# A change to a kernel

A Trainium2 kernel in raw Bass. Each change is traced through the code before it is run; then its result is given, and at the end why.

## The inputs

The reference program's inputs, by name, type and shape:

~~~text
L0_attn_hidden_states: float32 [16, 256, 128]
L0_attn_Wq: float32 [128, 128]
L0_attn_bq: float32 [128]
L0_attn_Wk: float32 [128, 128]
L0_attn_bk: float32 [128]
L0_attn_Wv: float32 [128, 128]
L0_attn_bv: float32 [128]
L0_attn_Wfq: float32 [128, 128]
L0_attn_bfq: float32 [128]
L0_attn_Wfk: float32 [128, 128]
L0_attn_bfk: float32 [128]
L0_ffn_norm_scale: float32 [128]
L0_ffn_gate_w: float32 [32, 128]
L0_ffn_gate_b: float32 [32]
L0_ffn_w1: float32 [32, 256, 128]
L0_ffn_b1: float32 [32, 256]
L0_ffn_w2: float32 [32, 128, 128]
L0_ffn_b2: float32 [32, 128]
~~~

## The kernel

This version passes the check below. Parts that the changes do not touch are left out, as marked.

~~~python
from contextlib import ExitStack
import concourse.bass as bass
from concourse import mybir
P = 128
H = 128
NTOK = 4096
NTILE = NTOK // P
NCHUNK = 2
CT = NTILE // NCHUNK
NE = 32
TOPK = 4
PAIRS = CT * TOPK
GT = 4
# ... lines 14 to 16 left out
GW = GT * H
SLOTS = ST * P
NB = CT // 2
NHEAD = 16
# ... lines 21 to 23 left out
NPHASE = 2 * NCHUNK
NRG = CT // GT
# ... lines 26 to 32 left out
CTA = 10
COMB_B = 2
CTB = 4
DENSE = 1
ROUTED = (CT, CT, CT - DENSE, CT - DENSE)
SUMMED = [TOPK * sum(ROUTED[:ph]) for ph in range(NPHASE + 1)]
TD = CT - DENSE
# ... lines 40 to 42 left out
XBUF = 4
# ... lines 44 to 52 left out
X_AXIS = mybir.AxisListType.X
# ... lines 54 to 69 left out
def build(nc, x, wq, bq, wk, bk, wvT, bv, wfqT, bfq, wfkT, bfk,
          nscale, gwT, gate_b, w12T, b1, b2, out, xs, ys):
    with ExitStack() as ctx:
        def sb(name, shape, dt=F32):
            return ctx.enter_context(nc.sbuf_tensor(name, shape, dt))
        def sem(name):
            return ctx.enter_context(nc.semaphore(name))
        X = sb("X", [P, NTILE * H])
        U = sb("U", [P, CT * H])
        planes = sb("planes", [P, NTILE * 2 * H], U16)
        W = sb("W", [P, NE * EW])
        YG = sb("YG", [P, PAIRS, H])
        xP = sb("xP", [P, XBUF, 2 * GW], U16)
        xT = sb("xT", [P, 2, GW])
        lin = sb("lin", [P, 2, GW])
        swish = sb("swish", [P, 2, GW])
        hid = sb("hid", [P, 2, GW])
        hidT = sb("hidT", [P, 2, GW])
# ... lines 88 to 94 stand in the diff
        before = sb("before", [P, P], BF16)
        ones = sb("ones", [P, P], BF16)
        parts_on = sb("parts_on", [96, P], BF16)
        expert_no = sb("expert_no", [P, NE], BF16)
# ... lines 99 to 103 left out
        headcol = sb("headcol", [P, NHEAD])
        scale_col = sb("scale_col", [P, 1])
        gw = sb("gw", [P, NE])
        gb_f = sb("gb_f", [96, NE])
        gb_r = swish[0:96, 0, 2 * H:2 * H + NE]
        gb_p = sb("gb_p", [96, NE], BF16)
        b1_f = sb("b1_f", [96, 2 * H])
        b1_r = swish[0:96, 0, 0:2 * H]
        b1_p = sb("b1_p", [96, 2 * H], BF16)
        b1_3 = sb("b1_3", [3, NE * 2 * H], BF16)
        b2_s = sb("b2_s", [P, H])
        wq_s = sb("wq_s", [P, H])
        wk_s = sb("wk_s", [P, H])
        wfq_s = sb("wfq_s", [P, H])
        wfk_s = sb("wfk_s", [P, H])
        bqk_s = sb("bqk_s", [P, 2])
        qkvW = sb("qkvW", [P, 3 * H])
        abias_f = sb("abias_f", [96, 3 * H])
        abias_r = swish[0:96, 1, 0:3 * H]
# ... lines 123 to 132 left out
        tT = xT
        top = sb("top", [P, CT * 8])
        topi = sb("topi", [P, CT * 8], U32)
        chosen = sb("chosen", [P, NCHUNK * PAIRS * NE], BF16)
        place = sb("place", [P, PAIRS * NE])
# ... lines 138 to 140 left out
        tsum = sb("tsum", [P, NRG * NE], BF16)
# ... lines 142 to 147 left out
        base = sb("base", [P, NE])
        pos = sb("pos", [P, PAIRS], I32)
        pos_a = sb("pos_a", [P, PAIRS], I32)
        pos_b = sb("pos_b", [P, PAIRS], I32)
        row = sb("row", [P, NCHUNK * PAIRS], I32)
        dlog = sb("dlog", [P, PAIRS])
        elog = sb("elog", [P, PAIRS])
        esum = sb("esum", [P, CT])
        erec = sb("erec", [P, CT])
        wtop = sb("wtop", [P, NCHUNK * PAIRS])
        arow = lin
        aT = hidT[:, 0].rearrange("p (s n) -> p s n", s=2)
        nmax = sb("nmax", [P, 2, 4])
        esm = swish[:].rearrange("p s (a h) -> p s a h", a=4)
        ssum = sb("ssum", [P, 2, 4])
# ... lines 163 to 170 stand in the diff
        diag = xP[:, 0:2, :].bitcast(F32)[:, :, 0:DW]
        PS = ctx.enter_context(nc.psum_tensor("PS", [P, 8, 512], F32))
        TP = [PS[:, 0, :], PS[:, 1, :]]
        H1 = [PS[:, 2:4, :].rearrange("p a n -> p (a n)"), PS[:, 4:6, :].rearrange("p a n -> p (a n)")]
        HT = [PS[:, 0, :], PS[:, 6, :]]
        YP = [PS[:, 7, :], PS[:, 1, :]]
        LOG = [PS[:, 2, 0:GT * NE], PS[:, 5, 0:GT * NE]]
        RANK = PS[:, 3, :]
        CNT = PS[0:NE, 4, 0:1]
        SPAN = PS[0:NE, 4, 2:3]
# ... lines 181 to 187 stand in the diff
        KV = PS[:, 6, 0:H + 2]
        CTX = PS[:, 7, 0:2 * KVW].rearrange("p (a n) -> p a n", a=2)
        x_loaded = [sem(f"x_loaded{g}") for g in range(NRG)]
        x_rest_loaded = sem("x_rest_loaded")
        router_loaded = sem("router_loaded")
        b_loaded = sem("b_loaded")
        attn_loaded = sem("attn_loaded")
        w_loaded = sem("w_loaded")
        zero_ready = sem("zero_ready")
# ... lines 197 to 205 left out
        norm_ready = sem("norm_ready")
        u_done = sem("u_done")
        u2_done = sem("u2_done")
# ... lines 209 to 214 stand in the diff
        b2_added = sem("b2_added")
        uT_done = sem("uT_done")
        tT_done = sem("tT_done")
# ... lines 218 to 233 left out
        turned = sem("turned")
        xT_ready = sem("xT_ready")
        xT_half_ready = sem("xT_half_ready")
# ... lines 237 to 243 stand in the diff
        dhid_ready = sem("dhid_ready")
        diag_ready = sem("diag_ready")
        dturned = sem("dturned")
# ... lines 247 to 260 left out
        combined = sem("combined")
# ... lines 262 to 285 left out
        xs_v = [a.bitcast(U16).rearrange("(g r) n -> g r n", r=GW) for a in xs]
        ys_v = [a.rearrange("(g p q) h -> g p (q h)", p=P, q=GT) for a in ys]
        ZN = 8 * H
        zero = YG[:, 0:8, :].rearrange("p (o a) h -> p o (a h)", o=1)
        ZW = PAIRS // 2 * H
        NZ = SLOTS * H // (P * ZW)
        assert NZ * P * ZW == SLOTS * H
        NROUTER, NB12, NATTN, NW = 3, 3 + TOPK, 7 + 3, 1
        NCONST = 20
        def w1_pair(k):
            return W[:, bass.ds(k * (2 * EW), 2 * EW)].rearrange("p (e n) -> p e n", n=EW)[:, :, 0:2 * H]
        def joined(r, q0, q1):
            return xT[:, r, q0 * P:q1 * P].bitcast(U16).rearrange("p (q n w) -> p w q n", q=q1 - q0, w=2)
        def halves_of(b, q0, q1):
            return xP[:, b, :].rearrange("p (w n q) -> p w q n", q=GT, w=2)[:, :, q0:q1]
# ... lines 301 to 312 left out
        def _(sp):
            for g in range(NRG):
                t = slice(g * GT, (g + 1) * GT)
                sp.dma_start(X[:, g * GW:(g + 1) * GW].rearrange("p (t h) -> p t h", h=H), x_v[0][:, t])\
                    .then_inc(x_loaded[g], 16)
            sp.dma_start(scale_col[:], nscale).then_inc(router_loaded, 16)
            sp.dma_start(gw[:], gwT).then_inc(router_loaded, 16)
            sp.dma_start(gb_f[:], gate_b.partition_broadcast(96)).then_inc(router_loaded, 16)
            for r in range(3):
                sp.dma_start(b1_f[NE * r:NE * r + NE, :], b1).then_inc(b_loaded, 16)
            for k in range(TOPK):
                sp.dma_start(b2_s[NE * k:NE * k + NE, :], b2).then_inc(b_loaded, 16)
            sp.wait_ge(zero_ready, 1)
            for c in range(NCHUNK):
                for z in range(NZ):
                    sp.dma_start(xs[c].rearrange("(z p a) h -> z p (a h)", z=NZ, p=P)[z]
                                 .rearrange("p (o n) -> p o n", n=ZN), zero.broadcast_to([P, ZW // ZN, ZN]))\
                        .then_inc(filled[c], 16)
                if c == 0:
                    for d in range(1, NCHUNK):
                        sp.dma_start(X[:, d * CT * H:(d + 1) * CT * H].rearrange("p (t h) -> p t h", h=H),
                                     x_v[d]).then_inc(x_rest_loaded, 16)
                    sp.dma_start(W[:], w12T).then_inc(w_loaded, 16)
                    for dst, src in ((wq_s, wq), (wk_s, wk), (wfq_s, wfqT), (wfk_s, wfkT)):
                        sp.dma_start(dst[:], src).then_inc(attn_loaded, 16)
                    sp.dma_start(qkvW[:, 2 * H:3 * H], wvT).then_inc(attn_loaded, 16)
                    sp.dma_start(bqk_s[:, 0:1], bq).then_inc(attn_loaded, 16)
                    sp.dma_start(bqk_s[:, 1:2], bk).then_inc(attn_loaded, 16)
                    for n, src in enumerate((bfq, bfk, bv)):
                        sp.dma_start(abias_f[:, n * H:(n + 1) * H], src.partition_broadcast(96)).then_inc(attn_loaded, 16)
                    sp.wait_ge(bias_ready, 2)
# ... lines 344 to 349 stand in the diff
                    wait_count(sp, xT_half_ready, k + (f * NGF + c * NG - XBUF + 1))
                    sp.dma_start_transpose(xP[:, b, :].rearrange("p (w n) -> p w n", w=2),
                                           xs_v[c][bass.ds(k, 1)].rearrange("g r n -> (g r) n"))\
                        .then_inc(xrow_loaded[b], 16)
                def store(c, k, r):
                    if isinstance(k, int) and k >= GROUPS[f]:
                        return
                    sp.wait_ge(yrow_ready, k + (f * NGF + c * NG + 1))
                    sp.dma_start(ys_v[c][bass.ds(k, 1)].rearrange("g p n -> (g p) n"), yrow[:, r, :])\
                        .then_inc(yrow_stored[r], 16)
                lead = STORE_LAG + 2
                for c in range(NCHUNK):
# ... lines 362 to 364 left out
                    sp.wait_ge(scattered[c], 16 * TOPK * (ROUTED[c] + f * ROUTED[NCHUNK + c]))
# ... lines 366 to 369 left out
                    with sp.Fori(0, (NG - lead) // XBUF) as i:
# ... lines 371 to 377 left out
            for c in range(NCHUNK):
                for g in range(NCG):
                    first, stop = g * CG, min((g + 1) * CG, TD)
                    if c and g == NCG - 1:
                        stop -= 1
                    sp.wait_ge(b2_added, NCHUNK + c + 1)
                    sp.wait_ge(combined, SUMMED[NCHUNK + c] + TOPK * stop)
                    t = c * CT + first
                    sp.dma_start(out_v[c * NCG + g][:, 0:stop - first],
                                 X[:, t * H:(t + stop - first) * H].rearrange("p (t h) -> p t h", h=H)).then_inc(out_stored, 16)
                    if c and g == NCG - 2:
                        sp.wait_ge(dense_added, 1)
                        for d in range(NCHUNK):
                            t = d * CT + TD
                            sp.dma_start(out_v[t // CG][:, t % CG], X[:, t * H:(t + 1) * H]).then_inc(out_stored, 16)
            sp.wait_ge(combined, SUMMED[NPHASE])
            t = CT + TD - 1
            sp.dma_start(out_v[t // CG][:, t % CG], X[:, t * H:(t + 1) * H]).then_inc(out_stored, 16)
            sp.wait_ge(out_stored, 16 * (NCHUNK * NCG + NCHUNK + 1))
        @block.gpsimd
        def _(pool):
            made = [0]
            def step(ins):
                made[0] += 1
                ins.then_inc(const_step, 1)
            g = nc.gpsimd
            g.memset(YG[:, 0:8, :], 0.0).then_inc(zero_ready, 1)
            step(g.memset(ident[:], 0.0))
            step(g.memset(before[:], 1.0))
            step(g.memset(centre[:], -1.0 / H))
            step(g.memset(overH[:], 1.0 / H))
            step(g.memset(ends[:], 1.0))
            step(g.memset(starts128[:], 128.0))
            step(g.memset(headblock[:], 1.0))
            step(g.memset(headcol[:], 1.0))
# ... lines 413 to 428 left out
            step(g.affine_select(out=headcol[:], in_=headcol[:], compare_op=ALU.is_ge, fill=0.0,
# ... lines 430 to 433 left out
            step(g.affine_select(out=headcol[:], in_=headcol[:], compare_op=ALU.is_ge, fill=0.0,
# ... lines 435 to 437 left out
            for q in range(NRG):
                ch = chosen[:, q * GT * TOPK * NE:(q + 1) * GT * TOPK * NE].rearrange("p (t k e) -> p t k e", k=TOPK, e=NE)
# ... lines 440 to 443 left out
                with nc.allow_low_precision(reason="sums of at most one 1, then of at most four"):
# ... lines 445 to 448 left out
                    if q < NRG - 1:
# ... lines 450 to 469 left out
            def keep_to_front(i):
                if 20 <= i < 32 and (i - 20) % 3 == 0:
                    pool.wait_ge(mask_ready, NRG + (i - 20) // 3 + 1)
# ... lines 473 to 475 left out
                    pool.wait_ge(based, 2 * NCHUNK)
                elif i == 35:
                    pool.wait_ge(fold_done, 1)
# ... lines 479 to 485 stand in the diff
                    pool.wait_ge(b2_added, 1)
            def keep_to_attention(c, i):
                ph = NCHUNK + c
# ... lines 489 to 493 left out
                elif i == 47 or i == 49:
                    pool.wait_ge(logits_done, ph * NRG + (i - 45) // 2)
                elif 53 <= i < 53 + 2 * NRG and i % 2:
                    pool.wait_ge(mask_ready, ph * NRG + (i - 51) // 2)
                elif i == 61:
# ... lines 499 to 505 stand in the diff
                keep_to_b2(i)
                if i > 25 and i % 2:
                    pool.wait_ge(dhid_ready, (i - 21) // 2)
            def scatter(ph):
# ... lines 510 to 513 left out
                for t in range(ROUTED[ph]):
                    if t % GT == 0:
                        pool.wait_ge(planes_ready, NRG * ph + t // GT + 1)
# ... lines 517 to 520 left out
                    for k in range(TOPK):
# ... lines 522 to 527 left out
                        i = c * PAIRS + t * TOPK + k
# ... lines 529 to 532 left out
            def gather(ph):
# ... lines 534 to 539 left out
                for t in range(ROUTED[ph]):
                    if ph and t % CG == 0:
                        pool.wait_ge(combined, SUMMED[ph - 1] + TOPK * min(t + CG, ROUTED[ph - 1]))
                    wait_count(pool, gathered[t % 2], 16 * TOPK * tiles_gathered(ph, t))
                    for k in range(TOPK):
# ... lines 545 to 550 left out
                        i = c * PAIRS + t * TOPK + k
# ... lines 552 to 554 left out
                        ).then_inc(last_gathered if ph == NPHASE - 1 and (t, k) == (TD - 1, TOPK - 1)
# ... lines 556 to 562 left out
        def _(act):
# ... lines 564 to 567 left out
            def route(ph, n):
# ... lines 569 to 571 left out
                wait_count(act, uT_done, NRG * ph)
                wait_count(act, planes_ready, NRG * ph)
# ... lines 574 to 579 left out
                if ph == 0:
                    act.wait_ge(router_loaded, 16 * NROUTER)
                for q in range(NRG):
# ... lines 583 to 588 left out
                    a.activation(tT[:, q % 2, :], TP[q % 2], ACT.Copy, scale=scale_col[:, 0:1]).then_inc(tT_done, 1)
                    if q == 0:
                        rows(GT, CT // 2)
                if ph >= NCHUNK:
                    act.wait_ge(scattered[c], 16 * PAIRS * (ph // NCHUNK))
                for q in range(NRG):
# ... lines 595 to 598 left out
                    a.activation(hid[:, q % 2, :], U[:, q * GW:(q + 1) * GW], ACT.Copy, bias=1.0).then_inc(lifted, 1)
# ... lines 600 to 614 left out
            def experts(f):
                g0 = f * NGF
                def copy_y(n, r, m, c=0):
# ... lines 618 to 620 left out
                    a.activation(yrow[:, r, 0:tiles * H], YP[r][:, 0:tiles * H], ACT.Copy).then_inc(yrow_ready, counts)
# ... lines 622 to 627 left out
                def copy_hid(n, r):
                    tiles, counts = group(f, n)
                    act.wait_ge(turned, n + (g0 + counts))
                    a.activation(hidT[:, r, 0:tiles * P], HT[r][:, 0:tiles * P], ACT.Copy).then_inc(hidT_ready, counts)
                def join(n, r, b, rounds):
                    act.wait_ge(xrow_loaded[b], (rounds + (g0 // XBUF + 1)) * 16)
                    a.activation(joined(r, GT // 2, GT), halves_of(b, GT // 2, GT), ACT.Copy).then_inc(xT_half_ready, 1)
# ... lines 635 to 672 left out
            def attention(c, n):
# ... lines 674 to 676 left out
                def norm_rows(k, s):
                    wait_count(act, qkv_turned, k + (a0 - 1))
                    for i in range(2):
                        t = k * 2 + i
                        a.activation(arow[:, s, i * H:(i + 1) * H], X[:, bass.ds((t + c * CT) * H, H)], ACT.Identity,
                                     scale=rs[:, bass.ds(t, 1)], bias=nshift[:, bass.ds(t, 1)]).then_inc(arow_ready, 1)
                def step(k, r, m):
# ... lines 684 to 686 left out
                    if live(k, 0, NB):
                        act.wait_ge(qkv_turned, k + (a0 + 1))
                        a.activation(aT[:, r, :], PS[:, 0, 0:2 * H], ACT.Copy).then_inc(aT_ready, 1)
                    if live(k, 2, NB):
                        act.wait_ge(qkv_turned, k + (a0 + 1))
                        wait_count(act, ctx_kv_done, k + (b0 - 2))
                        a.activation(qT[:, r, :], PS[:, 1, 0:2 * H], ACT.Copy).then_inc(qT_ready, 1)
                    if live(k, 1, NB):
                        act.wait_ge(nmax_ready, k + n0)
                        wait_count(act, ctx_kv_done, k + (b0 - 2))
                        for i in range(4):
                            a.activation(esm[:, s, i, :], PS[:, 2 + 2 * s + i // 2, (i % 2) * H:(i % 2 + 1) * H], ACT.Exp,
                                         bias=nmax[:, s, i:i + 1], accum_out=ssum[:, s, i:i + 1]).then_inc(esm_ready, 1)
                    if c == 0 and live(k, 1, NB):
                        act.wait_ge(srec_ready, k + n0)
                        for i in range(2):
                            a.activation(vext[:, s, i, 0:H], PS[:, 2 + 2 * s + i, 2 * H:3 * H], ACT.Copy,
# ... lines 704 to 708 left out
            def shifted_w1(k, r, m):
                act.wait_ge(shift_done, k + 1)
                a.activation(w1_pair(k), TP[r].rearrange("p (e n) -> p e n", e=2), ACT.Copy).then_inc(w_ready, 1)
            sweep(act, 0, NE // 2, 0, shifted_w1)
# ... lines 713 to 721 stand in the diff
            for c in range(NCHUNK):
                attention(c, NCHUNK + 2 * c)
                route(NCHUNK + c, NCHUNK + 2 * c + 1)
            experts(1)
            add_b2(1)
            def dense_step(e, r):
# ... lines 728 to 734 left out
                if live(e, 2, NE):
                    act.wait_ge(dturned, e - 1)
                    wait_count(act, dy_done, e - 3)
                    a.activation(dhidT[:, r, :], DHT[r], ACT.Copy).then_inc(dhidT_ready, 1)
                if live(e, 0, NE):
                    wait_count(act, dturned, e - 1)
# ... lines 741 to 747 stand in the diff
            v = nc.vector
            linked = [0]
            def link(ins):
                linked[0] += 1
                ins.then_inc(chain, 1)
                dve.wait_ge(chain, linked[0])
            def stats(t, c):
                v.bn_stats(st[:, bass.ds(t * 6, 6)], X[:, bass.ds(t * H, H)]).then_inc(stats_done[c], 1)
            def normalise(c, done, n, rows):
# ... lines 757 to 761 left out
                link(v.tensor_tensor(var[:], s6[:, 2, :], s6[:, 5, :], ALU.add))
                link(v.scalar_tensor_tensor(dif[:], dif[:], 0.25, dif[:], ALU.mult, ALU.mult))
                link(v.scalar_tensor_tensor(var[:], var[:], 1.0 / H, dif[:], ALU.mult, ALU.add))
                link(v.tensor_scalar(vq[:, 0:CT], var[:], EPS, None, ALU.add))
                v.scalar_tensor_tensor(vq[:, CT:2 * CT], vq[:, 0:CT], EPS, var[:], ALU.mult, ALU.add)\
                    .then_inc(var_ready, 1)
                dve.wait_ge(std_ready, n + 1)
                link(v.reciprocal(rs[:], vq[:]))
                v.scalar_tensor_tensor(nshift[:], sum2[:], -0.5, rs[:, rows], ALU.mult, ALU.mult)\
                    .then_inc(norm_ready, 1)
            def route(ph, n, between=None):
                c = ph % NCHUNK
                normalise(c, 1 if ph < NCHUNK else 3, n, slice(CT, 2 * CT))
                link(v.tensor_scalar(bscale[:], rs[:, 0:CT], 0.5, 1.0, ALU.mult, ALU.add))
                v.scalar_tensor_tensor(bshift[:], sum2[:], -0.25, rs[:, 0:CT], ALU.mult, ALU.mult).then_inc(res_ready, 1)
                dve.wait_ge(norm_ready, n + 1)
                wait_count(dve, uT_done, NRG * ph)
                wait_count(dve, planes_ready, NRG * ph)
                for t in VECTOR_TILES:
                    i = (c * CT + t) * H
                    v.tensor_scalar(U[:, t * H:(t + 1) * H], X[:, i:i + H], rs[:, CT + t:CT + t + 1], nshift[:, t:t + 1],
                                    ALU.mult, ALU.add).then_inc(u2_done, 1)
                if between:
                    between()
                if ph == 0:
                    dve.wait_ge(router_loaded, 16 * NROUTER)
                    split(gb_f, gb_r, gb_p)
                    dve.wait_ge(const_step, NCONST)
                link(v.tensor_copy(EXPERT, expert_no[:]))
                for q in range(NRG):
                    Q = ph * NRG + q
# ... lines 793 to 816 left out
                    with nc.allow_low_precision(reason="sums of at most one 1, then of at most four"):
# ... lines 818 to 823 left out
                        if q < NRG - 1:
                            dve.wait_ge(mask_ready, Q + 1)
                            v.tensor_reduce(tsum[:, q * NE:(q + 1) * NE], m.rearrange("p (t e) -> p e t", e=NE),
                                            X_AXIS, ALU.add).then_inc(tsum_ready, 1)
                t8 = top[:].rearrange("p (t k) -> p t k", k=8)
                tk = [P, CT, TOPK]
                v.tensor_tensor(dlog[:].rearrange("p (t k) -> p t k", k=TOPK), t8[:, :, 0:TOPK],
                                t8[:, :, 0:1].broadcast_to(tk), ALU.subtract).then_inc(dlog_ready, 1)
# ... lines 832 to 834 left out
                with nc.allow_low_precision(reason="integers up to 16"):
                    v.tensor_reduce(ntiles[:], over[:], X_AXIS, ALU.add).then_inc(ntiles_ready, 1)
# ... lines 837 to 845 left out
                def slots(first, stop):
# ... lines 847 to 849 left out
                    pl = place[:, first * TOPK * NE:stop * TOPK * NE]
# ... lines 851 to 856 left out
                def slots_to_rows(first, stop):
# ... lines 858 to 862 left out
                    v.scalar_tensor_tensor(row[:, c * PAIRS + first * TOPK:c * PAIRS + stop * TOPK], pos_b[:, pr],
                                           float(1 - P), pos_a[:, pr], ALU.mult, ALU.add).then_inc(rows_ready, stop - first)
# ... lines 865 to 907 left out
            class Combine:
                def __init__(self, t, r, m, c, f):
                    self.t, self.r, self.m, self.c, self.f, self.ph = t, r, m, c, f, f * NCHUNK + c
                def add(self, j):
# ... lines 912 to 914 left out
                    else:
                        dve.wait_ge(combined, t * TOPK + (base + j))
                    xt = X[:, bass.ds(t * H + self.c * CT * H, H)]
                    v.scalar_tensor_tensor(xt, YG[:, bass.ds(t * TOPK + j, 1), :].rearrange("p o h -> p (o h)"),
                                           wtop[:, bass.ds(t * TOPK + (self.c * PAIRS + j), 1)], xt,
                                           ALU.mult, ALU.add).then_inc(combined, 1)
                def stats(self):
                    dve.wait_ge(combined, self.t * TOPK + (SUMMED[self.ph] + TOPK))
                    stats(self.t + self.c * CT, self.c)
            def experts(f):
# ... lines 925 to 928 left out
                def step(k, r, at, i=0, adding=None):
# ... lines 930 to 937 left out
                    if works:
                        dve.wait_ge(swish_ready, k + (g0 + counts - 1))
                        v.tensor_scalar(lin[:, s, :].rearrange("p (q f) -> p q f", q=GT)[:, 0:tiles], h1[:, 1, 0:tiles],
                                        1 - LIMIT, 1 + LIMIT, ALU.max, ALU.min).then_inc(lin_ready, counts)
                    add(1)
                    if works:
                        n = slice(0, tiles * H)
                        dve.wait_ge(lin_ready, k + (g0 + counts - 1))
                        v.scalar_tensor_tensor(hid[:, s, n], swish[:, s, n], cap[:, 0:1], lin[:, s, n], ALU.min, ALU.mult)\
# ... lines 947 to 957 left out
                if f == 0:
                    dve.wait_ge(cap_ready, 2)
                    dve.wait_ge(b2_added, NCHUNK)
# ... lines 961 to 969 left out
                with dve.Fori(0, CTA // 2 - 1) as i:
                    for j in range(4):
                        step(i * 4 + (COMB_A + j), j % 2, COMB_A + j, i, Combine(i * 2 + j // 2, j // 2, i, 0, f) if j % 2 else None)
                for k in range(COMB_A + 2 * CTA - 4, NGF + 1):
                    t = (k - COMB_A) // 2
                    step(k, k % 2, k, 0, Combine(t, t % 2, t // 2, 0, f) if k % 2 and t < CTA else None)
            def combine(ph, first, stop):
                c = ph % NCHUNK
# ... lines 978 to 985 stand in the diff
                    n = len(tiles)
                    ending = ph == NPHASE - 1 and t0 == TD - 1
                    for t in tiles:
                        dve.wait_ge(gathered[t % 2], 16 * (TOPK * (tiles_gathered(ph, t) + 1) - ending))
                    if t0 > first:
                        dve.wait_ge(combined, done - TOPK * 2)
                    for k in range(TOPK):
                        for t in tiles:
                            if k:
                                dve.wait_ge(combined, done + n * (k - 1) + t - t0 + 1)
                            if ending and k == TOPK - 1:
                                dve.wait_ge(last_gathered, 16)
                            xt = X[:, (c * CT + t) * H:(c * CT + t + 1) * H]
                            part = xt if ph == NCHUNK else PS[:, bank, t % GT * H:(t % GT + 1) * H]
                            w = c * PAIRS + t * TOPK + k
                            v.scalar_tensor_tensor(part if k < TOPK - 1 else xt, YG[:, t * TOPK + k, :], wtop[:, w:w + 1],
                                                   part if k else xt, ALU.mult, ALU.add).then_inc(combined, 1)
                    done += n * TOPK
                    if ph < NCHUNK:
                        for t in tiles:
                            dve.wait_ge(combined, done - n + t - t0 + 1)
                            stats(c * CT + t, c)
            def attention(c, n):
                n0, a0, b0 = c * NB, c * (NB + 2), c * (NB + 1)
                normalise(c, 2, n, slice(0, CT))
                def step(k, r):
# ... lines 1012 to 1018 left out
                    if live(k, 1, NB):
                        dve.wait_ge(qkv_turned, k + (a0 + 1))
                        v.tensor_reduce(nmax[:, s, :].rearrange("p (a b) -> p a b", a=2),
                                        PS[:, 2 + 2 * s:4 + 2 * s, 0:2 * H].rearrange("p a (b h) -> p a b h", b=2),
                                        X_AXIS, ALU.max, negate=True).then_inc(nmax_ready, 1)
                    add(0)
                    if live(k, 3, NB):
# ... lines 1026 to 1029 left out
                        v.tensor_tensor(CTX[:, :, 0:H].rearrange("p a (h d) -> p a h d", d=HD),
                                        CTX[:, :, 0:H].rearrange("p a (h d) -> p a h d", d=HD),
                                        drec[:].rearrange("p a (h o) -> p a h o", o=1).broadcast_to([P, 2, NHEAD, HD]),
                                        ALU.mult).then_inc(ctxs_ready, 1)
# ... lines 1034 to 1041 left out
                    if live(k, 1, NB):
# ... lines 1043 to 1046 left out
                        if c:
                            dve.wait_ge(srec_ready, k + n0)
                            v.tensor_tensor(vext[:, s, :, 0:H], PS[:, 2 + 2 * s:4 + 2 * s, 2 * H:3 * H],
                                            vext[:, s, :, H:H + 1].broadcast_to([P, 2, H]), ALU.mult)\
                                .then_inc(v_copied, 2)
                    if live(k, 2, NB):
                        dve.wait_ge(ctx_kv_done, k + (b0 - 1))
                        v.tensor_tensor(kvd[:, r, 0:H], KV[:, 0:H], headblock[:], ALU.mult).then_inc(kvd_ready, 1)
                        v.tensor_tensor(kvd[:, r, H:KVW], headcol[:], KV[:, H:H + 1].broadcast_to([P, NHEAD]),
                                        ALU.mult).then_inc(kvd_ready, 1)
# ... lines 1057 to 1067 left out
            link(v.memset(parts_on[:], 0.0))
            for r in range(3):
                link(v.memset(parts_on[NE * r:NE * r + 1, :], 1.0))
            for s in range(2):
                link(v.memset(vext[:, s, :, H:H + 2], 1.0))
            for c in range(NCHUNK):
# ... lines 1074 to 1083 left out
                if c == 0:
                    dve.wait_ge(b_loaded, 16 * NB12)
                    link(v.tensor_scalar(b1_f[:, H:2 * H], b1_f[:, H:2 * H], 1.0, None, ALU.add))
                    split(b1_f, b1_r, b1_p)
                    link(v.tensor_tensor(centre[:], centre[:], ident[:], ALU.add))
                    v.tensor_scalar(centre[:], centre[:], scale_col[:, 0:1], None, ALU.mult).then_inc(centre_ready, 1)
            dve.wait_ge(fold_done, 1)
            dve.wait_ge(attn_loaded, 16 * NATTN)
            v.tensor_copy(qkvW[:, 0:2 * H], PS[:, 6, 0:2 * H]).then_inc(fold_copied, 1)
            v.tensor_tensor(abias_f[:, 0:2 * H], abias_f[:, 0:2 * H], PS[0:96, 7, 0:2 * H], ALU.add).then_inc(fold_copied, 1)
            dve.wait_ge(fold_copied, 2)
            split(abias_f, abias_r, abias_p)
            def weigh_b2(f):
# ... lines 1097 to 1124 stand in the diff
                def step(e, r):
                    dve.wait_ge(dswish_ready, e + 1)
                    wait_count(dve, dhid_ready, e - 1)
                    v.tensor_scalar(dlin[:, r, :].rearrange("p (c f) -> p c f", f=H),
                                    DH1[r].rearrange("p (c g f) -> p g c f", g=2, f=H)[:, 1],
                                    1 - LIMIT, 1 + LIMIT, ALU.max, ALU.min).then_inc(dlin_ready, 1)
                    dve.wait_ge(dlin_ready, e + 1)
                    wait_count(dve, dturned, e - 1)
                    v.scalar_tensor_tensor(dhid[:, r, :], dswish[:, r, :], cap[:, 0:1], dlin[:, r, :], ALU.min, ALU.mult)\
                        .then_inc(dhid_ready, 1)
# ... lines 1135 to 1140 stand in the diff
                with dve.Fori(0, NE // (2 * span) - 1) as i:
                    for j in range(2 * span):
                        step(i * (2 * span) + (2 * span + j), j % 2)
                        tile = Combine(i * 2 + (2 + j // span), j // span, i + 1, NCHUNK - 1, 1)
# ... lines 1145 to 1152 left out
                    step(e, e % 2)
                xd = X[:].rearrange("p (c n) -> p c n", c=NCHUNK)[:, :, TD * H:(TD + 1) * H]
                dve.wait_ge(dy_done, NE)
# ... lines 1156 to 1162 stand in the diff
            slots, slots_to_rows, weights = route(NCHUNK, NCHUNK + 1, lambda: combine(NCHUNK - 1, CTB, CTB + 6))
            slots(GT, CT)
            slots_to_rows(GT, CT)
            weights()
            combine(NCHUNK - 1, CTB + 6, CT)
            attention(1, NCHUNK + 2)
            slots, slots_to_rows, weights = route(NCHUNK + 1, NCHUNK + 3)
            slots(GT, CT)
            slots_to_rows(GT, CT)
# ... lines 1172 to 1179 stand in the diff
            te = nc.tensor
            def turn(dst, src, n):
                for q in range(n):
                    last = te.transpose(dst[:, q * P:(q + 1) * P], src[:, q * H:(q + 1) * H], ident[:])
                return last
            def route(ph):
                c = ph % NCHUNK
                def turned(q):
                    pe.wait_ge(u_done, CT // 2 * ph + (q + 1) * (GT // 2))
                    pe.wait_ge(u2_done, CT // 2 * ph + (q + 1) * (GT // 2))
                    wait_count(pe, tT_done, ph * NRG + q - 1)
                    turn(TP[q % 2], U[:, q * GW:(q + 1) * GW], GT).then_inc(uT_done, 1)
                def scores(q):
                    pe.wait_ge(tT_done, ph * NRG + q + 1)
                    wait_count(pe, topi_done, (ph * NRG + q - 1) * GT)
                    for i in range(GT):
                        te.matmul(LOG[q % 2][:, i * NE:(i + 1) * NE], tT[:, q % 2, i * P:(i + 1) * P], gw[:],
# ... lines 1197 to 1199 left out
                    te.matmul(LOG[q % 2].rearrange("p (t e) -> p t e", e=NE), parts_on[:],
                              gb_p[:].rearrange("p (o e) -> p o e", o=1).broadcast_to([96, GT, NE]), start=False, stop=True)\
                        .then_inc(logits_done, 1)
                def rank(q):
                    pe.wait_ge(mask_ready, ph * NRG + q + 1)
# ... lines 1205 to 1208 left out
                    if q == NRG - 1:
                        for i in range(GT):
                            last = te.matmul(CNT, own[i], ones[:, 0:1], start=False, stop=(i == GT - 1))
                        last.then_inc(counted, 1)
                    te.matmul(RANK[:, first:stop], before[:], mask[:, first:stop], start=(q == 0), stop=False)
                    for i in range(GT - 1):
                        n = GT - 1 - i
                        te.matmul(RANK[:, first + (i + 1) * NE:stop].rearrange("p (t e) -> p t e", e=NE), ones[:],
                                  own[i].rearrange("p (o e) -> p o e", o=1).broadcast_to([P, n, NE]),
                                  start=False, stop=(q == NRG - 1 and n == 1))
                    if q < NRG - 1:
                        pe.wait_ge(tsum_ready, ph * (NRG - 1) + q + 1)
                        ts = tsum[:, q * NE:(q + 1) * NE]
                        te.matmul(CNT, ts, ones[:, 0:1], start=(q == 0), stop=False)
                        te.matmul(RANK[:, stop:end].rearrange("p (t e) -> p t e", e=NE), ones[:],
                                  ts.rearrange("p (o e) -> p o e", o=1).broadcast_to([P, (end - stop) // NE, NE]),
                                  start=False, stop=False)
                turned(0)
                for q in range(NRG):
                    if q + 1 < NRG:
# ... lines 1229 to 1240 left out
                te.matmul(EID, ones[0:NE, 0:1], ended[:], start=True, stop=True).then_inc(eid_done, 1)
            def experts(f):
# ... lines 1243 to 1248 left out
                def turn_hid(n, r):
                    tiles, counts = group(f, n)
                    pe.wait_ge(hid_ready, n + (g0 + counts))
                    turn(HT[r], hid[:, r, :], tiles).then_inc(turned, counts)
                def first_product(n, r):
# ... lines 1254 to 1257 left out
                    for q in range(tiles):
                        h1 = H1[r][:, q * 2 * H:(q + 1) * 2 * H]
                        last = te.matmul(h1, xT[:, r, q * P:(q + 1) * P], W[:, bass.ds(es[q], 2 * H)],
                                         start=True, stop=True)
                    last.then_inc(h1_ready, counts)
                def second_product(n, r):
# ... lines 1264 to 1267 left out
                    for q in range(tiles):
                        last = te.matmul(YP[r][:, q * H:(q + 1) * H], hidT[:, r, q * P:(q + 1) * P],
                                         W[:, bass.ds(es[q] + 2 * H, H)], start=True, stop=True)
                    last.then_inc(y_ready, counts)
# ... lines 1272 to 1298 left out
            def attention(c):
                n0 = c * NB
                def step(k, r, m):
                    s = 1 - r
                    if live(k, 1, NB):
                        pe.wait_ge(aT_ready, k + n0)
                        wait_count(pe, v_copied, (k + (n0 - 2)) * 2)
                        for i in range(2):
                            o = PS[:, 2 + 2 * s + i, 0:3 * H]
                            te.matmul(o, parts_on[:], abias_p[:], start=True, stop=False)
                            te.matmul(o, aT[:, s, i * P:(i + 1) * P], qkvW[:], start=False, stop=True)
                    if live(k, 0, NB):
                        pe.wait_ge(arow_ready, (k + (n0 + 1)) * 2)
                        wait_count(pe, aT_ready, k + n0)
                        last = turn(PS[:, 0, :], arow[:, r, :], 2)
                        if not live(k, 2, NB):
                            last.then_inc(qkv_turned, 1)
                    if live(k, 2, NB):
                        pe.wait_ge(esm_ready, (k + (n0 - 1)) * 4)
                        wait_count(pe, qT_ready, k + (n0 - 2))
                        for i in range(2):
                            last = te.transpose(PS[:, 1, i * P:(i + 1) * P], esm[:, r, 2 * i, :], ident[:])
                        last.then_inc(qkv_turned, 1)
                    if live(k, 3, NB):
# ... lines 1323 to 1325 left out
                        for i in range(2):
                            last = te.matmul(CTX[:, i, :], qT[:, s, i * P:(i + 1) * P], kvd[:, s, :],
                                             start=True, stop=True)
                        if not live(k, 2, NB):
                            last.then_inc(ctx_kv_done, 1)
                    if live(k, 2, NB):
                        pe.wait_ge(v_copied, (k + (n0 - 1)) * 2)
                        wait_count(pe, kvd_ready, (k + (n0 - 2)) * 2)
                        for i in range(2):
                            last = te.matmul(KV, esm[:, r, 2 * i + 1, :], vext[:, r, i, :], start=(i == 0), stop=(i == 1))
                        last.then_inc(ctx_kv_done, 1)
                sweep(pe, 4, NB, 3, step, steps=4)
            pe.wait_ge(const_step, NCONST)
            for i in range(NIDLE):
                te.matmul(TP[0], ones[:], ones[:, 0:1].broadcast_to([P, GW]), start=True, stop=True)
            pe.wait_ge(router_loaded, 16 * NROUTER)
            for c in range(NCHUNK):
                route(c)
            pe.wait_ge(attn_loaded, 16 * NATTN)
            for n, (w, wf) in enumerate(((wq_s, wfq_s), (wk_s, wfk_s))):
                te.matmul(PS[:, 6, n * H:(n + 1) * H], w[:], wf[:], start=True, stop=True)
            for n, wf in enumerate((wfq_s, wfk_s)):
                last = te.matmul(PS[0:96, 7, n * H:(n + 1) * H], bqk_s[:, n:n + 1].broadcast_to([P, 96]), wf[:],
                                 start=True, stop=True)
# ... lines 1350 to 1367 stand in the diff
            pe.wait_ge(centre_ready, 1)
            def shift(k, r, m):
                wait_count(pe, w_ready, k - 1)
                o = TP[r].rearrange("p (e n) -> p e n", e=2)
                te.matmul(o, centre[:], w1_pair(k), start=True, stop=False)
                te.matmul(o, overH[:], b1_3[:, bass.ds(k * (4 * H), 4 * H)].rearrange("p (e n) -> p e n", e=2),
# ... lines 1374 to 1377 left out
            pe.wait_ge(b_loaded, 16 * NB12)
            pe.wait_ge(fold_copied, 2)
            pe.wait_ge(rows_ready, CT * NCHUNK)
            add_b2(0)
            for f in range(2):
                pe.wait_ge(route_done, (f + 1) * NCHUNK)
                pe.wait_ge(rows_ready, CT * (f + 1) * NCHUNK)
                if f == 0:
                    pe.wait_ge(b2_added, NCHUNK)
                for i in range(NIDLE_E[f]):
                    te.matmul(YP[0], ones[:], ones[:, 0:1].broadcast_to([P, GW]), start=True, stop=True)
# ... lines 1389 to 1397 left out
            add_b2(1)
            def dense_step(e, r):
                s = 1 - r
                if live(e, 0, NE):
                    wait_count(pe, dlin_ready, e - 1)
                    for c in range(NCHUNK):
                        last = te.matmul(DH1[r][:, c * 2 * H:(c + 1) * 2 * H], denseT[:, c * P:(c + 1) * P],
                                         W[:, bass.ds(e * EW, 2 * H)], start=True, stop=True)
                    last.then_inc(dh1_ready, 1)
                if live(e, 2, NE):
# ... lines 1408 to 1410 left out
                    for c in range(NCHUNK):
                        last = te.matmul(DHT[r][:, c * P:(c + 1) * P], dhid[:, r, c * H:(c + 1) * H],
                                         diag[:, r, c * P:(c + 1) * P], start=True, stop=True)
                    last.then_inc(dturned, 1)
                if live(e, 3, NE):
                    pe.wait_ge(dhidT_ready, e - 2)
                    for c in range(NCHUNK):
                        last = te.matmul(DY[:, c, :], dhidT[:, s, c * P:(c + 1) * P],
                                         W[:, bass.ds(e * EW + (2 * H - 3 * EW), H)],
                                         start=isinstance(e, int) and e == 3, stop=isinstance(e, int) and e == NE + 2)
                    last.then_inc(dy_done, 1)
            pe.wait_ge(denseT_ready, NCHUNK)
            pe.wait_ge(b2_added, NPHASE)
# ... lines 1424 to 1458 left out
~~~

## The check

Each version is built for the chip and then run in the instruction-level simulator with its race detector on. The run must end, and the outputs must be finite and agree with the reference within bounds. A version can fail by a data race, a semaphore race, a deadlock, NaN or inf, wrong values, a read of memory that it has not written, or a refusal by the build. The simulator fills memory that was never written with NaN and refuses most reads of bytes that still belong to an earlier tile. The race detector takes semaphore waits and drains, with what follows from them, as order. Queue order serves between TensorE's matmuls and transposes, except in the row-tile case below; on another engine it does not order a compute instruction's write after an earlier compute instruction's read, whatever the distance. It also counts as data races, when nothing orders them, two engines on one PSUM bank and 32-partition quadrant, reads included; two matmuls from different row tiles of one tiling mode into one bank and quadrant; and two Pool instructions in which different Q7 cores both read or both write the same 16 partitions, the cores being counted from each operand's start partition. A wait on an engine's compute instruction covers its earlier compute instructions. Most reads of SBUF or PSUM bytes last written under another tensor's name are refused, padding included.

## Change 1, to the kernel above

~~~diff
--- before.py
+++ after.py
@@ -88,7 +88,6 @@
         yrow = sb("yrow", [P, 2, GW])
         cap = sb("cap", [P, 1])
         denseT = sb("denseT", [P, NCHUNK * P])
-        dense_w = sb("dense_w", [P, NCHUNK, NE])
         ident = sb("ident", [P, P])
         centre = sb("centre", [P, P])
         overH = sb("overH", [3, P], BF16)
@@ -163,8 +162,11 @@
         vext = sb("vext", [P, 2, 2, H + 2])
         qT = hidT[:, 1].rearrange("p (s n) -> p s n", s=2)
         kvd = sb("kvd", [P, 2, KVW])
-        weightsT = [[swish[:].rearrange("p s n -> p (s n)"), hid[:].rearrange("p s n -> p (s n)")],
-                    [xT[:].rearrange("p s n -> p (s n)"), hidT[:].rearrange("p s n -> p (s n)")]]
+        wsum = lin
+        wsumT = swish
+        b2_d = xP[:, 2, :].bitcast(F32)
+        own_block = nmax[:, 0, :]
+        dense_w = wsum[:, :, TD * NE:CT * NE]
         drec = sb("drec", [P, 2, NHEAD])
         DW = NCHUNK * P
         dswish, dlin, dhid, dhidT = (a[:, :, 0:DW] for a in (swish, lin, hid, hidT))
@@ -181,7 +183,7 @@
         BASE = PS[:, 4, 4:4 + NE]
         EID = PS[0:1, 4, 64:64 + ST]
         EXPERT = PS[:, 7, 384:384 + NE]
-        WTOP = [PS[:, 5, 256 + c * PAIRS:256 + (c + 1) * PAIRS] for c in range(NCHUNK)]
+        WTOP = [PS[:, 2, 256 + c * PAIRS:256 + (c + 1) * PAIRS] for c in range(NCHUNK)]
         DH1 = [PS[:, 4, :], PS[:, 5, :]]
         DHT = [PS[:, 7, 0:DW], PS[:, 2, 0:DW]]
         DY = PS[:, 0:2, 0:H]
@@ -209,6 +211,7 @@
         res_ready = sem("res_ready")
         base_done = sem("base_done")
         weighted = sem("weighted")
+        b2_spread = sem("b2_spread")
         b2_turned = sem("b2_turned")
         b2_copied = sem("b2_copied")
         b2_done = sem("b2_done")
@@ -237,7 +240,6 @@
         h1_ready = sem("h1_ready")
         y_ready = sem("y_ready")
         denseT_ready = sem("denseT_ready")
-        dense_w_ready = sem("dense_w_ready")
         dh1_ready = sem("dh1_ready")
         dswish_ready = sem("dswish_ready")
         dlin_ready = sem("dlin_ready")
@@ -344,6 +346,7 @@
                     for q in range(3):
                         sp.dma_start(b1_3[q:q + 1, :].rearrange("o (e n) -> o e n", n=2 * H),
                                      b1_p[NE * q:NE * q + NE, :]).then_inc(b1_spread, 16)
+            sp.wait_ge(b2_done, NCHUNK)
             def experts(f):
                 def load(c, k, b):
                     wait_count(sp, xT_ready, k + (f * NGF + c * NG - XBUF + 1))
@@ -479,7 +482,7 @@
                 elif 36 <= i < 36 + NE // 2:
                     pool.wait_ge(w_ready, i - 35)
                 elif i == 54:
-                    pool.wait_ge(b2_copied, 2)
+                    pool.wait_ge(b2_copied, 1)
                 elif i == 58:
                     pool.wait_ge(b2_done, 1)
                 elif i == 61:
@@ -499,7 +502,7 @@
                     pool.wait_ge(counted, ph + 1)
             def keep_to_b2(i):
                 if i == 16:
-                    pool.wait_ge(b2_copied, 4 * NCHUNK)
+                    pool.wait_ge(b2_copied, 2 * NCHUNK)
                 elif i == 20 or i == 24:
                     pool.wait_ge(b2_done, NCHUNK + (i - 16) // 4)
             def keep_to_dense(i):
@@ -713,9 +716,7 @@
             def add_b2(f):
                 for c in range(NCHUNK):
                     act.wait_ge(b2_turned, f * NCHUNK + c + 1)
-                    for i in range(2):
-                        a.activation(weightsT[c][i], PS[:, 2 * i:2 * i + 2, :].rearrange("p b n -> p (b n)"), ACT.Copy)\
-                            .then_inc(b2_copied, 1)
+                    a.activation(wsumT[:, c, :], PS[:, c, :], ACT.Copy).then_inc(b2_copied, 1)
             add_b2(0)
             act.wait_ge(b2_done, NCHUNK)
             experts(0)
@@ -741,7 +742,7 @@
                     for c in range(NCHUNK):
                         a.activation(diag[:, r, c * P:(c + 1) * P], ident[:], ACT.Copy,
                                      scale=dense_w[:, c, bass.ds(e, 1)]).then_inc(diag_ready, 1)
-            act.wait_ge(dense_w_ready, NCHUNK)
+            act.wait_ge(weighted, 2 * NCHUNK)
             sweep(act, 4, NE, 3, dense_body(dense_step))
         @block.vector
         def _(dve):
@@ -978,8 +979,7 @@
                 bank = 6 if c else 0
                 if ph == 0:
                     dve.wait_ge(hidT_ready, NGF - 1)
-                if ph != NCHUNK:
-                    dve.wait_ge(b2_added, ph // NCHUNK * NCHUNK + NCHUNK)
+                dve.wait_ge(b2_added, NCHUNK + 1 if ph == NCHUNK else ph // NCHUNK * NCHUNK + NCHUNK)
                 done = SUMMED[ph] + TOPK * first
                 for t0 in range(first, stop, 2):
                     tiles = range(t0, min(t0 + 2, stop))
@@ -1097,28 +1097,25 @@
                 dve.wait_ge(base_done, CT * NCHUNK * (f + 1))
                 for c in range(NCHUNK):
                     link(v.tensor_copy(WTOP[c], wtop[:, c * PAIRS:(c + 1) * PAIRS]))
+                link(v.tensor_reduce(own_block, headcol[:].rearrange("p (i n) -> p i n", i=GT), X_AXIS, ALU.add))
+                v.tensor_tensor(b2_d.rearrange("p (i h) -> p i h", h=H), b2_s[:].rearrange("p (o h) -> p o h", o=1)
+                                .broadcast_to([P, GT, H]), own_block.rearrange("p (i o) -> p i o", o=1).broadcast_to([P, GT, H]),
+                                ALU.mult).then_inc(b2_spread, 1)
                 for c in range(NCHUNK):
                     if c:
-                        dve.wait_ge(b2_turned, f * NCHUNK + c)
-                        if f:
-                            dve.wait_ge(dense_w_ready, c)
-                    v.tensor_tensor(place[:].rearrange("p (t e) -> p t e", e=NE),
-                                    chosen[:, c * PAIRS * NE:(c + 1) * PAIRS * NE].rearrange("p (t e) -> p t e", e=NE),
-                                    WTOP[c].rearrange("p (t o) -> p t o", o=1).broadcast_to([P, PAIRS, NE]), ALU.mult)\
-                        .then_inc(weighted, 1)
-                    if f:
-                        dve.wait_ge(weighted, NCHUNK + c + 1)
-                        v.tensor_reduce(dense_w[:, c, :], place[:, TD * TOPK * NE:CT * TOPK * NE]
-                                        .rearrange("p (k e) -> p e k", e=NE), X_AXIS, ALU.add).then_inc(dense_w_ready, 1)
-            def add_b2(f):
-                if f:
-                    dve.wait_ge(combined, SUMMED[NCHUNK + 1])
-                    dve.wait_ge(dense_w_ready, NCHUNK)
-                for c in range(NCHUNK):
-                    dve.wait_ge(b2_done, f * NCHUNK + c + 1)
-                    xc = X[:, c * CT * H:(c + 1) * CT * H]
-                    b = 0 if c else 4
-                    v.tensor_tensor(xc, xc, PS[:, b:b + 4, :].rearrange("p b n -> p (b n)"), ALU.add).then_inc(b2_added, 1)
+                        dve.wait_ge(weighted, f * NCHUNK + c)
+                    link(v.tensor_tensor(place[:].rearrange("p (t e) -> p t e", e=NE),
+                                         chosen[:, c * PAIRS * NE:(c + 1) * PAIRS * NE].rearrange("p (t e) -> p t e", e=NE),
+                                         WTOP[c].rearrange("p (t o) -> p t o", o=1).broadcast_to([P, PAIRS, NE]), ALU.mult))
+                    pl = place[:].rearrange("p (t k n) -> p k t n", k=2, n=2 * NE)
+                    link(v.tensor_tensor(pl[:, 0], pl[:, 0], pl[:, 1], ALU.add))
+                    v.tensor_tensor(wsum[:, c, :].rearrange("p (t e) -> p t e", e=NE), pl[:, 0, :, 0:NE], pl[:, 0, :, NE:2 * NE],
+                                    ALU.add).then_inc(weighted, 1)
+            def add_b2(f, c):
+                dve.wait_ge(b2_done, f * NCHUNK + c + 1)
+                xc = X[:, c * CT * H:(c + 1) * CT * H]
+                b = 0 if c else 4
+                v.tensor_tensor(xc, xc, PS[:, b:b + 4, :].rearrange("p b n -> p (b n)"), ALU.add).then_inc(b2_added, 1)
             def dense():
                 ph = NPHASE - 1
                 span = 3
@@ -1135,6 +1132,8 @@
                 dve.wait_ge(b2_added, NPHASE)
                 for e in range(2 * span):
                     step(e, e % 2)
+                    if CTA + 2 + e < TD:
+                        combine(NCHUNK, CTA + 2 + e, CTA + 3 + e)
                     if e % span == span - 1:
                         for k in range(TOPK):
                             Combine(e // span, e // span, 0, NCHUNK - 1, 1).add(k)
@@ -1156,7 +1155,8 @@
                 v.tensor_tensor(xd, xd, DY, ALU.add).then_inc(dense_added, 1)
                 combine(ph, NE // (2 * span) * 2, TD)
             weigh_b2(0)
-            add_b2(0)
+            for c in range(NCHUNK):
+                add_b2(0, c)
             experts(0)
             combine(0, CTA, CT)
             attention(0, NCHUNK)
@@ -1172,8 +1172,10 @@
             weights()
             experts(1)
             weigh_b2(1)
-            combine(NCHUNK, CTA, TD)
-            add_b2(1)
+            dve.wait_ge(combined, SUMMED[NCHUNK] + TOPK * CTA)
+            add_b2(1, 0)
+            combine(NCHUNK, CTA, CTA + 2)
+            add_b2(1, 1)
             dense()
         @block.tensor
         def _(pe):
@@ -1350,18 +1352,15 @@
             last.then_inc(fold_done, 1)
             def add_b2(f):
                 for c in range(NCHUNK):
-                    pe.wait_ge(weighted, f * NCHUNK + c + 1)
-                    if c:
-                        pe.wait_ge(b2_copied, 2 * (f * NCHUNK + c))
-                    for b in range(NRG):
-                        last = turn(PS[:, b, :], place[:, b * GW:(b + 1) * GW], GT)
-                    last.then_inc(b2_turned, 1)
-                for c in range(NCHUNK):
-                    for i in range(2):
-                        pe.wait_ge(b2_copied, 2 * (f * NCHUNK + c) + i + 1)
-                        for t in range(CT // 2):
-                            last = te.matmul(PS[:, (0 if c else 4) + 2 * i + t // GT, t % GT * H:(t % GT + 1) * H],
-                                             weightsT[c][i][:, t * P:(t + 1) * P], b2_s[:], start=True, stop=True)
+                    n = f * NCHUNK + c + 1
+                    pe.wait_ge(weighted, n)
+                    turn(PS[:, c, :], wsum[:, c, :], GT).then_inc(b2_turned, 1)
+                    pe.wait_ge(b2_copied, n)
+                    if c == 0:
+                        pe.wait_ge(b2_spread, f + 1)
+                    for q in range(NRG):
+                        last = te.matmul(PS[:, (0 if c else 4) + q, :], wsumT[:, c, q * GW // GT:(q + 1) * GW // GT], b2_d,
+                                         start=True, stop=True)
                     last.then_inc(b2_done, 1)
             pe.wait_ge(w_loaded, 16 * NW)
             pe.wait_ge(b1_spread, 16 * 3)
~~~

### Trace

**Step 1. Hunks in order.**
- The tensor `dense_w` is dropped.
- `weightsT` goes. New names: `wsum = lin`, `wsumT = swish`, `b2_d` on xP buffer 2 as F32, `own_block` on nmax, and `dense_w` as columns 480:512 of `lin`.
- `WTOP` moves from bank 5 to bank 2, columns 256:384.
- `b2_spread` is added and `dense_w_ready` removed.
- SP waits `b2_done` >= 2 before its expert loads.
- Pool's `b2_copied` waits go from 2 to 1 and from 8 to 4.
- ACT makes one copy per chunk, and its dense phase waits `weighted` >= 4.
- `combine` for ph 2 waits `b2_added` >= 3.
- `weigh_b2` builds `b2_d` and sums four expert weights per token. `add_b2` is split per chunk.
- `dense` and the DVE tail interleave `combine(NCHUNK, ...)` with the adds.
- PE makes one four-block turn and four 512-column matmuls per chunk.

**Step 2. Is the arithmetic the same?** `place` is [P, 2048]: t=16, k=4, e=32. The view `(t k n)` with k=2, n=64 makes `pl[:, 0]` hold (k0,k1) and `pl[:, 1]` hold (k2,k3). The first add gives k0+k2 and k1+k3; the second adds columns 0:32 to 32:64 into 16x32 = 512 of `wsum`. Block q of 128 columns holds tiles 4q..4q+3, so its transpose has row 32i+e. `b2_s` holds b2 at rows 32k..32k+31. `b2_d` must be b2 where the row's i equals the column's i. `own_block` sums `headcol` in fours; if column n marks partitions 8n..8n+7 (as 16 heads over 128 rows suggest; the affine lines are left out), the sum is 1 exactly for p//32 == i. Output column i*128+h of bank q is then tile 4q+i, which matches `X[:, c*CT*H...]`. The values agree.

**Step 3. Operands.** `b2_d` is 1024 U16 = 512 F32 at an aligned offset, a legal 512-column moving operand for one bank. Both matmul operands are F32. The weight multiply has one PSUM input, `WTOP`, and `chosen` is in SBUF, so the Vector rule of the Trainium skill's PSUM page, at most one tensor input from PSUM, is kept. The reduction is F32, so low precision does not arise. `headcol` follows DVE's `const_step` wait, and `b2_s` follows `b_loaded`.

**Step 4. DVE's own order in `weigh_b2`.** Each dependent pair is separated by `link`, which waits on `chain`. The `b2_d` product reads `own_block` after a link. For c=1, `place` is rewritten after `weighted` >= 1 (f=0) or >= 3 (f=1), that is, after the last read of `place` completes. Closed.

**Step 5. PSUM, f=0.** Does chunk 0's product meet a bank still in use? PE waits `weighted` 1, turns into bank 0, waits `b2_copied` 1, then writes banks 4..7. DVE is meanwhile reading `WTOP[1]` for chunk 1, now in bank 2, so it is disjoint. Chunk 1 turns into bank 1 after `weighted` 2, by which time `WTOP` reads have ended. It writes banks 0..3 after `b2_copied` 2, so ACT has left banks 0 and 1. DVE's `add_b2(0, 0)` reads 4..7 while PE is on 0..3. No shared bank remains. ACT's earlier read of bank 0 in `shifted_w1` meets the first turn as it did before; the lines just after the shift are left out, and this hunk does not alter that pair.

**Step 6. PSUM, f=1.** Bank 2 is now `H1[0]`'s. DVE writes `WTOP` there after `experts(1)`, where it waited `swish_ready` for each group, following PE's write and ACT's read. PE's remaining work uses HT and YP banks 0, 6, 7 and 1. Banks 1 and 7 are rewritten only after `b2_copied` 3 or later; ACT's queue is FIFO and a wait covers its earlier `copy_y`. Bank 0 was read before `hidT_ready`.

**Step 7. `b2_d` against xP loads.** In f=0 the first load could overwrite buffer 2 under the matmul; `sp.wait_ge(b2_done, NCHUNK)` stops that. Could that wait deadlock? The constants, W, fills and `b1_spread` DMAs are issued earlier, so nothing leading to `b2_done` 2 lies behind it. In f=1 `b2_d` is written after `experts(1)`. ACT's and DVE's joins precede `h1_ready`, then `swish_ready`, which DVE waits on. `diag` uses buffers 0 and 1 only. Whether a trailing load goes unconsumed stands in omitted lines.

**Step 8. Aliases on `lin`, `swish` and `nmax`.** PE reads `wsum` before `b2_done`; DVE waits that before writing `lin` in experts or as `dlin`. `dlin` covers 0:256, while `dense_w` is 480:512, so it survives all dense steps. ACT reads it after `weighted` 4 (2+2 increments). `dswish` overwrites `wsumT` after `dh1_ready`, behind PE's `b2_added` 4 wait, hence after the matmul reads. ACT's first f=0 write to `swish` follows `b2_turned`, after DVE's split reads. `nmax` is rewritten by attention later, under waits.

**Step 9. Tail order and X.** DVE waits `combined` >= 128+40, the tiles 0..9 of ph 2, then adds b2 to chunk 0. `combine(2, 10, 12)` waits `b2_added` 3, with done = 168; it ends at 176. `add_b2(1, 1)` touches chunk 1 only. In `dense`, e=0 calls combine 12 with done = 176, and for n=1 waits 177, 178, 179; e=1 begins at 180, e=2 at 184 and ends at 188 = SUMMED[3]. Only then does the first ph 3 `Combine.add` run (e=2), so the count matches its base. Ph 2 accumulates in X, so banks 0..3 are untouched by it.

**Step 10. Removed waits and output.** The old add waited `SUMMED[3]`; chunk 0 tiles 10..14 now receive b2 first, and the sum commutes. SP stores chunk 0 after `b2_added` 3 and `combined` for its stop, covering both writers. Tile 15 waits `dense_added`.

**Step 11. Deadlock through Pool.** `b2_copied` reaches 4 and `b2_done` 4, meeting the new thresholds. Both follow from `weighted`, before DVE needs tiles 10..14. Might a gather of tiles 12..14 sit behind `dhid_ready` 3? The earlier order needed those tiles before any dense step, and Pool's order is not changed. Ph 3 gathers wait on `combined`, which DVE advances without them up to 188. No cycle appears.

**Step 12. Forecast.** No fault was found. The riskiest new access is `b2_d` in xP buffer 2 beside the transposing loads; SP's `b2_done` wait closes f=0 and the `swish_ready` chain closes f=1. Residual doubt lies in omitted lines: trailing loads, Pool pacing. The version is expected to pass.

Verdict before the run: it passes the check (chance of passing: 84 in 100).

### Result

The version passed the check. It also gave the right result on a Trainium2 chip.

## Why change 1 passed

A near version was refused by the build:

~~~text
AssertionError: ran out of SBUF while allocating tensor kvd (dt.float32[128, 2, 144]); need 1152B, have 64B (base=229280, top=229344)
  line 1444, in kernel: build(nc, *args, out, xs, ys)
  line 164, in build: kvd = sb("kvd", [P, 2, KVW])
  line 74, in sb: return ctx.enter_context(nc.sbuf_tensor(name, shape, dt))
~~~

From that version to this one (the hunks that bear on the fault; 3 others are left out):

~~~diff
--- before.py
+++ after.py
@@ -111,5 +111,5 @@
         b1_p = sb("b1_p", [96, 2 * H], BF16)
         b1_3 = sb("b1_3", [3, NE * 2 * H], BF16)
-        b2_s = sb("b2_s", [P, GW])
+        b2_s = sb("b2_s", [P, H])
         wq_s = sb("wq_s", [P, H])
         wk_s = sb("wk_s", [P, H])
@@ -165,4 +165,6 @@
         wsum = lin
         wsumT = swish
+        b2_d = xP[:, 2, :].bitcast(F32)
+        own_block = nmax[:, 0, :]
         dense_w = wsum[:, :, TD * NE:CT * NE]
         drec = sb("drec", [P, 2, NHEAD])
@@ -210,4 +212,5 @@
         base_done = sem("base_done")
         weighted = sem("weighted")
+        b2_spread = sem("b2_spread")
         b2_turned = sem("b2_turned")
         b2_copied = sem("b2_copied")
@@ -344,4 +347,5 @@
                         sp.dma_start(b1_3[q:q + 1, :].rearrange("o (e n) -> o e n", n=2 * H),
                                      b1_p[NE * q:NE * q + NE, :]).then_inc(b1_spread, 16)
+            sp.wait_ge(b2_done, NCHUNK)
             def experts(f):
                 def load(c, k, b):
@@ -1095,5 +1098,11 @@
                 for c in range(NCHUNK):
                     link(v.tensor_copy(WTOP[c], wtop[:, c * PAIRS:(c + 1) * PAIRS]))
+                link(v.tensor_reduce(own_block, headcol[:].rearrange("p (i n) -> p i n", i=GT), X_AXIS, ALU.add))
+                v.tensor_tensor(b2_d.rearrange("p (i h) -> p i h", h=H), b2_s[:].rearrange("p (o h) -> p o h", o=1)
+                                .broadcast_to([P, GT, H]), own_block.rearrange("p (i o) -> p i o", o=1).broadcast_to([P, GT, H]),
+                                ALU.mult).then_inc(b2_spread, 1)
                 for c in range(NCHUNK):
+                    if c:
+                        dve.wait_ge(weighted, f * NCHUNK + c)
                     link(v.tensor_tensor(place[:].rearrange("p (t e) -> p t e", e=NE),
                                          chosen[:, c * PAIRS * NE:(c + 1) * PAIRS * NE].rearrange("p (t e) -> p t e", e=NE),
@@ -1348,6 +1357,8 @@
                     turn(PS[:, c, :], wsum[:, c, :], GT).then_inc(b2_turned, 1)
                     pe.wait_ge(b2_copied, n)
+                    if c == 0:
+                        pe.wait_ge(b2_spread, f + 1)
                     for q in range(NRG):
-                        last = te.matmul(PS[:, (0 if c else 4) + q, :], wsumT[:, c, q * GW // GT:(q + 1) * GW // GT], b2_s[:],
+                        last = te.matmul(PS[:, (0 if c else 4) + q, :], wsumT[:, c, q * GW // GT:(q + 1) * GW // GT], b2_d,
                                          start=True, stop=True)
                     last.then_inc(b2_done, 1)
~~~

The nearest break was SBUF space. The near version declared `b2_s = sb("b2_s", [P, GW])`, which is 512 float32 or 2048 B per partition. The build stopped at `kvd`: 1152 B needed, 64 B left, so 1088 B short.

The passing version keeps `b2_s` at `[P, H]`, 512 B, which gives back 1536 B. That leaves 1600 B before `kvd`, 448 B after it, and 320 B after `drec` (128 B), if nothing left out allocates later. The change itself adds no tensor and drops `dense_w` (256 B).

The block-diagonal copy now lives in `b2_d = xP[:, 2, :].bitcast(F32)`, 2048 B already allocated, with its mask in `nmax`. That alias creates a new hazard: the transposing load into `xP` buffer 2. `sp.wait_ge(b2_done, NCHUNK)` holds the first loads behind the matmuls that read `b2_d`, and `b2_spread` orders its writer before them.

The near version also lacked `dve.wait_ge(weighted, f * NCHUNK + c)` before `place` is rewritten, likely a race by the check's rule that queue order does not put a write after an earlier read; not run. The capacity rule comes from the message, the race rule from the check.

The trace in hindsight. The forecast was right. Step 7 decided it: `b2_d` in `xP` buffer 2, closed by SP's `b2_done` wait for f=0. Step 4 rightly named the `weighted` wait that protects `place`. Recounted: 128+40 = 168, 176 after tile 11, 188 after tile 14; thresholds 4 and 4 in step 11; `dense_w` at 480:512 against `dlin` at 0:256.

No step added up space; with no new tensor none was needed.

Step 2 (`headcol`), step 5 (end of the shift), step 7 (trailing loads) and step 11 (Pool's order) rested on left-out lines. The pass settles these for the simulator's check; the right result on the chip was reported separately.

To carry over. When a nearly full kernel replaces a widened SBUF tensor by a view of an existing buffer, add up the bytes saved, then find the wait that keeps the buffer's next writer, here a DMA load, behind the view's last read.
